# Start-up of the attention pipeline: filler matmuls for the PE clock, first Newton iteration moved to the Vector engine, key-buffer clearing and last weight split rescheduled

A Trainium2 kernel in raw Bass, reviewed for correctness before it was run.

## The reference

~~~python
import numpy as np
import jax
import jax.numpy as jnp
def _softmax(x, axis=-1):
    return jax.nn.softmax(x, axis=axis)
def _gelu(x):
    return jax.nn.gelu(x, approximate=True)
def _silu(x):
    return jax.nn.silu(x)
def _sigmoid(x):
    return jax.nn.sigmoid(x)
def _layernorm(x, axis=-1, eps=1e-05):
    m = jnp.mean(x, axis=axis, keepdims=True)
    v = jnp.var(x, axis=axis, keepdims=True)
    return (x - m) / jnp.sqrt(v + eps)
def _scatter_add(tgt, idx, src, axis=0):
    return tgt.at[idx].add(src)
def _segment_sum(src, seg, n):
    return jax.ops.segment_sum(src, seg, n)
kernel_name = 'mk_lm_tower_d1_tok_ids2048_r4_9b2d18'
def setup_inputs(seed: int=0):
    np.random.seed(seed)
    _w = jnp.asarray
    def _rec_inputs():
        import jax
        import jax.numpy as jnp
        _rk = jax.random.key(seed)
        x = jax.random.randint(jax.random.fold_in(_rk, 1), (64, 128), 0, 127998, jnp.int32)
        return x
    x = _rec_inputs()
    def _L0_tok_setup():
        import jax, jax.numpy as jnp
        import numpy as np
        VOCAB, D_MODEL, RANK = (32000, 512, 16)
        B, S = (4, 1024)
        key = jax.random.key(seed)
        k1, k2, k3, k4 = jax.random.split(key, 4)
        x = jax.random.randint(k1, (B, S), 0, VOCAB, dtype=jnp.int64)
        base_weight = jax.random.normal(k2, (VOCAB, D_MODEL), dtype=jnp.float32) * 0.02
        lora_A = jax.random.normal(k3, (RANK, VOCAB), dtype=jnp.float32) * 0.02
        lora_B = jax.random.normal(k4, (D_MODEL, RANK), dtype=jnp.float32) * 0.02
        return {'x': x, 'base_weight': base_weight, 'lora_A': lora_A, 'lora_B': lora_B}
    _L0_tok_all = _L0_tok_setup()
    _L0_tok_in = {k: v for k, v in _L0_tok_all.items() if k in ('base_weight', 'lora_A', 'lora_B')}
    del _L0_tok_all
    def _L0_attn_setup():
        import jax, jax.numpy as jnp
        import numpy as np
        import math
        D_MODEL = 512
        N_HEADS = 16
        Q_PROJ = D_MODEL // 4
        KV_PROJ = D_MODEL // 4
        DH = D_MODEL // N_HEADS
        LN_EPS = 1e-05
        def _layernorm(x, gamma, beta):
            mu = jnp.mean(x, axis=-1, keepdims=True)
            var = jnp.var(x, axis=-1, keepdims=True)
            return (x - mu) * jax.lax.rsqrt(var + LN_EPS) * gamma + beta
        key = jax.random.key(seed)
        ks = jax.random.split(key, 7)
        B, S = (2, 512)
        x = jax.random.normal(ks[0], (B, S, D_MODEL), dtype=jnp.float32)
        W_dq = 0.01 * jax.random.normal(ks[1], (D_MODEL, Q_PROJ), dtype=jnp.float32)
        W_uq = 0.01 * jax.random.normal(ks[2], (Q_PROJ, D_MODEL), dtype=jnp.float32)
        W_dkv = 0.01 * jax.random.normal(ks[3], (D_MODEL, KV_PROJ), dtype=jnp.float32)
        W_ukv = 0.01 * jax.random.normal(ks[4], (KV_PROJ, 2 * D_MODEL), dtype=jnp.float32)
        W_o = 0.01 * jax.random.normal(ks[5], (D_MODEL, D_MODEL), dtype=jnp.float32)
        q_ln_g = jnp.ones((Q_PROJ,), jnp.float32)
        q_ln_b = jnp.zeros((Q_PROJ,), jnp.float32)
        kv_ln_g = jnp.ones((KV_PROJ,), jnp.float32)
        kv_ln_b = jnp.zeros((KV_PROJ,), jnp.float32)
        return {'x': x, 'W_dq': W_dq, 'W_uq': W_uq, 'q_ln_g': q_ln_g, 'q_ln_b': q_ln_b, 'W_dkv': W_dkv, 'W_ukv': W_ukv, 'kv_ln_g': kv_ln_g, 'kv_ln_b': kv_ln_b, 'W_o': W_o}
    _L0_attn_all = _L0_attn_setup()
    _L0_attn_in = {k: v for k, v in _L0_attn_all.items() if k in ('W_dq', 'W_uq', 'q_ln_g', 'q_ln_b', 'W_dkv', 'W_ukv', 'kv_ln_g', 'kv_ln_b', 'W_o')}
    del _L0_attn_all
    def _L0_ffn_setup():
        import jax, jax.numpy as jnp
        import numpy as np
        B, S, EMB = (4, 512, 512)
        LAT, HID = (128, 256)
        E, K = (16, 8)
        SCALE = 2.5
        def _w(key, shape, fan_in):
            return jax.random.normal(key, shape, jnp.float32) * fan_in ** (-0.5)
        def _sqrelu(x):
            return jnp.square(jax.nn.relu(x))
        key = jax.random.key(seed)
        ks = jax.random.split(key, 11)
        return {'x': jax.random.normal(ks[0], (B, S, EMB), jnp.float32), 'sw1': _w(ks[1], (HID, EMB), EMB), 'swg': _w(ks[2], (HID, EMB), EMB), 'sw2': _w(ks[3], (EMB, HID), HID), 'rw1': _w(ks[4], (E, HID, LAT), LAT), 'rwg': _w(ks[5], (E, HID, LAT), LAT), 'rw2': _w(ks[6], (E, LAT, HID), HID), 'Wg': _w(ks[7], (E, EMB), EMB), 'Wdown': _w(ks[8], (LAT, EMB), EMB), 'Wup': _w(ks[9], (EMB, LAT), LAT), 'biases': jnp.zeros((E,), jnp.float32)}
    _L0_ffn_all = _L0_ffn_setup()
    _L0_ffn_in = {k: v for k, v in _L0_ffn_all.items() if k in ('sw1', 'swg', 'sw2', 'rw1', 'rwg', 'rw2', 'Wg', 'Wdown', 'Wup', 'biases')}
    del _L0_ffn_all
    return {'x': x, 'L0_tok_base_weight': _L0_tok_in['base_weight'], 'L0_tok_lora_A': _L0_tok_in['lora_A'], 'L0_tok_lora_B': _L0_tok_in['lora_B'], 'L0_attn_W_dq': _L0_attn_in['W_dq'], 'L0_attn_W_uq': _L0_attn_in['W_uq'], 'L0_attn_q_ln_g': _L0_attn_in['q_ln_g'], 'L0_attn_q_ln_b': _L0_attn_in['q_ln_b'], 'L0_attn_W_dkv': _L0_attn_in['W_dkv'], 'L0_attn_W_ukv': _L0_attn_in['W_ukv'], 'L0_attn_kv_ln_g': _L0_attn_in['kv_ln_g'], 'L0_attn_kv_ln_b': _L0_attn_in['kv_ln_b'], 'L0_attn_W_o': _L0_attn_in['W_o'], 'L0_ffn_sw1': _L0_ffn_in['sw1'], 'L0_ffn_swg': _L0_ffn_in['swg'], 'L0_ffn_sw2': _L0_ffn_in['sw2'], 'L0_ffn_rw1': _L0_ffn_in['rw1'], 'L0_ffn_rwg': _L0_ffn_in['rwg'], 'L0_ffn_rw2': _L0_ffn_in['rw2'], 'L0_ffn_Wg': _L0_ffn_in['Wg'], 'L0_ffn_Wdown': _L0_ffn_in['Wdown'], 'L0_ffn_Wup': _L0_ffn_in['Wup'], 'L0_ffn_biases': _L0_ffn_in['biases']}
def reference(x, L0_tok_base_weight, L0_tok_lora_A, L0_tok_lora_B, L0_attn_W_dq, L0_attn_W_uq, L0_attn_q_ln_g, L0_attn_q_ln_b, L0_attn_W_dkv, L0_attn_W_ukv, L0_attn_kv_ln_g, L0_attn_kv_ln_b, L0_attn_W_o, L0_ffn_sw1, L0_ffn_swg, L0_ffn_sw2, L0_ffn_rw1, L0_ffn_rwg, L0_ffn_rw2, L0_ffn_Wg, L0_ffn_Wdown, L0_ffn_Wup, L0_ffn_biases):
    import jax
    import jax.numpy as jnp
    def _L0_tok_ref(x, base_weight, lora_A, lora_B):
        import jax, jax.numpy as jnp
        import numpy as np
        VOCAB, D_MODEL, RANK = (32000, 512, 16)
        B, S = (4, 1024)
        base_out = base_weight[x]
        ar = lora_A.T[x]
        lora_out = jnp.einsum('bsr,dr->bsd', ar, lora_B)
        return base_out + lora_out
    def _L0_attn_ref(x, W_dq, W_uq, q_ln_g, q_ln_b, W_dkv, W_ukv, kv_ln_g, kv_ln_b, W_o):
        import jax, jax.numpy as jnp
        import numpy as np
        import math
        D_MODEL = 512
        N_HEADS = 16
        Q_PROJ = D_MODEL // 4
        KV_PROJ = D_MODEL // 4
        DH = D_MODEL // N_HEADS
        LN_EPS = 1e-05
        def _layernorm(x, gamma, beta):
            mu = jnp.mean(x, axis=-1, keepdims=True)
            var = jnp.var(x, axis=-1, keepdims=True)
            return (x - mu) * jax.lax.rsqrt(var + LN_EPS) * gamma + beta
        B, S, D = x.shape
        H, dh = (N_HEADS, DH)
        cq = _layernorm(x @ W_dq, q_ln_g, q_ln_b)
        Q = cq @ W_uq
        ckv = _layernorm(x @ W_dkv, kv_ln_g, kv_ln_b)
        KV = ckv @ W_ukv
        K, V = (KV[..., :D], KV[..., D:])
        q = Q.reshape(B, S, H, dh).transpose(0, 2, 1, 3)
        k = K.reshape(B, S, H, dh).transpose(0, 2, 1, 3)
        v = V.reshape(B, S, H, dh).transpose(0, 2, 1, 3)
        scores = jnp.einsum('bhqd,bhkd->bhqk', q, k) / math.sqrt(float(dh))
        causal = jnp.tril(jnp.ones((S, S), dtype=bool))
        scores = jnp.where(causal, scores, -jnp.inf)
        attn = jax.nn.softmax(scores, axis=-1)
        o = jnp.einsum('bhqk,bhkd->bhqd', attn, v)
        o = o.transpose(0, 2, 1, 3).reshape(B, S, D)
        return o @ W_o.T
    def _L0_ffn_ref(x, sw1, swg, sw2, rw1, rwg, rw2, Wg, Wdown, Wup, biases):
        import jax, jax.numpy as jnp
        import numpy as np
        B, S, EMB = (4, 512, 512)
        LAT, HID = (128, 256)
        E, K = (16, 8)
        SCALE = 2.5
        def _w(key, shape, fan_in):
            return jax.random.normal(key, shape, jnp.float32) * fan_in ** (-0.5)
        def _sqrelu(x):
            return jnp.square(jax.nn.relu(x))
        b, s, d = x.shape
        x2 = x.reshape(-1, d)
        shared = x2 @ sw1.T * _sqrelu(x2 @ swg.T) @ sw2.T
        xl = x2 @ Wdown.T
        probas = jax.nn.sigmoid(x2 @ Wg.T)
        _, idx = jax.lax.top_k(probas + biases, K)
        p = jnp.take_along_axis(probas, idx, axis=-1)
        p = p / p.sum(-1, keepdims=True) * SCALE
        T = x2.shape[0]
        w_dense = jnp.zeros((T, E), x2.dtype).at[jnp.arange(T)[:, None], idx].add(p)
        acc = jnp.zeros_like(xl)
        for e in range(E):
            ye = xl @ rw1[e].T * _sqrelu(xl @ rwg[e].T) @ rw2[e].T
            acc = acc + w_dense[:, e:e + 1] * ye
        out = shared + acc @ Wup.T
        return out.reshape(b, s, d)
    h = _L0_tok_ref(x, L0_tok_base_weight, L0_tok_lora_A, L0_tok_lora_B)
    h = h + _L0_attn_ref(_layernorm(h, axis=-1), L0_attn_W_dq, L0_attn_W_uq, L0_attn_q_ln_g, L0_attn_q_ln_b, L0_attn_W_dkv, L0_attn_W_ukv, L0_attn_kv_ln_g, L0_attn_kv_ln_b, L0_attn_W_o)
    h = h + _L0_ffn_ref(_layernorm(h, axis=-1), L0_ffn_sw1, L0_ffn_swg, L0_ffn_sw2, L0_ffn_rw1, L0_ffn_rwg, L0_ffn_rw2, L0_ffn_Wg, L0_ffn_Wdown, L0_ffn_Wup, L0_ffn_biases)
    return h
_drawn_inputs = setup_inputs
def setup_inputs(seed=0):
    import zlib
    import numpy as np
    out = dict(_drawn_inputs(seed))
    spreads = {'L0_attn_q_ln_g': (1.0, 0.6),
     'L0_attn_q_ln_b': (0.0, 0.8),
     'L0_attn_kv_ln_g': (1.0, 0.2),
     'L0_attn_kv_ln_b': (0.0, 0.1),
     'L0_ffn_biases': (0.0, 0.1)}
    factors = {'L0_attn_W_dq': 3.629, 'L0_attn_W_uq': 3.798}
    for name, (base, spread) in spreads.items():
        noise = np.random.default_rng([zlib.crc32(name.encode()), seed]).standard_normal(out[name].shape)
        drawn = base * np.exp(spread * noise) if base else spread * noise
        out[name] = jnp.asarray(drawn.astype(out[name].dtype))
    for name, factor in factors.items():
        out[name] = (out[name] * factor).astype(out[name].dtype)
    return out
~~~

## The kernel before

This version passed the check below.

Parts that the change does not touch are left out, as marked.

~~~python
import concourse.bass as bass
from concourse import mybir
from contextlib import ExitStack
from dataclasses import dataclass
F32 = mybir.dt.float32
F32R = mybir.dt.float32r
BF16 = mybir.dt.bfloat16
I32 = mybir.dt.int32
ALU = mybir.AluOpType
ACT = mybir.ActivationFunctionType
AX = mybir.AxisListType
P = 128
D = 512
DC = D // P
VOCAB, RANK = 32000, 16
HEADS = 16
DH = D // HEADS
HPC = P // DH
SEQS = 64
TILES = 4
TOK = TILES * P
GROUPS = SEQS // TILES
EPS = 1e-5
RSQRT_MAGIC = 0x5F3759DF
NEWTON_OPS = 4 + 3 * 4
MASKED = -1e30
W_DQKV = 0
W_UQ = W_DQKV + DC * 256
W_UK = W_UQ + D
W_UV = W_UK + D
W_O = W_UV + D
W_ATTN = W_O + DC * D
W_PIECES = (slice(0, W_UQ), slice(W_UQ, W_O), slice(W_O, W_ATTN))
# ... lines 34 to 36 left out
def wait_alone(engine, semaphore, value, passed):
    if not (isinstance(value, int) and value <= 0):
        engine.wait_ge(semaphore, value)
        engine.sem_inc(passed, 1)
def rsqrt_seed(dve, step, base, var, v, nhalf, bits, y):
    dve.tensor_scalar(v, var, EPS, None, ALU.add).then_inc(step, 1)
    dve.tensor_scalar(nhalf, var, EPS, -0.5, ALU.add, ALU.mult).then_inc(step, 1)
    dve.wait_ge(step, base + 1)
    dve.tensor_scalar(bits, v.bitcast(I32), 1, None, ALU.logical_shift_right).then_inc(step, 1)
    dve.wait_ge(step, base + 3)
    dve.tensor_scalar(y.bitcast(I32), bits, -1, RSQRT_MAGIC, ALU.mult, ALU.add).then_inc(step, 1)
def rsqrt_steps(pool, step, base, nhalf, t, y, passed, steps=range(3)):
    for k in steps:
        pool.wait_ge(step, base + 4 + 4 * k)
        pool.tensor_tensor(t, nhalf, y, ALU.mult).then_inc(step, 1)
        pool.wait_ge(step, base + 5 + 4 * k)
        pool.tensor_tensor(t, t, y, ALU.mult).then_inc(step, 1)
        wait_alone(pool, step, base + 6 + 4 * k, passed)
        pool.tensor_scalar(t, t, 1.5, None, ALU.add).then_inc(step, 1)
        pool.wait_ge(step, base + 7 + 4 * k)
        pool.tensor_tensor(y, y, t, ALU.mult).then_inc(step, 1)
def shift_of(pool, done, count, mean, y, t, shift, passed):
    pool.tensor_tensor(t, mean, y, ALU.mult).then_inc(done, 1)
    wait_alone(pool, done, 2 * count + 1, passed)
    pool.tensor_scalar(shift, t, -1.0, None, ALU.mult).then_inc(done, 1)
SLOTS = TILES * DC
ROW_HEADS = 2
ROW_TILES = HPC // ROW_HEADS
ROWS = P // ROW_TILES
INV_LAG, NORM_LAG = 1, 1
T_LAG, C_LAG = 3, 2
RING = 8
PV_LAGS = (6, 5, 4, 4)
TURN_FIRST, COPY_FIRST = True, False
MIDWAY = {0: (("art", 0), ("art", 1)), 2: (("q", 1),), 3: (("v", 1),), 4: (("v", 3),), 5: (("v", 0),),
          6: (("k", 2),), 7: (("q", 3), ("k", 3)), 8: (("out", 0),), 9: (("ct", 0), ("ct", 1)),
          10: (("out", 1), ("k", 0)), 11: (("xt", 0),), 12: (("out", 2), ("xt", 1)),
          13: (("out", 3), ("xt", 2)), 14: (("wd", 0), ("xt", 3)), 15: (("wd", 1), ("q", 0))}
END = {0: (("k", 1), ("q", 2)), 2: (("h", 0), ("h", 1)), 3: (("h", 2),), 4: (("v", 2),), 5: (("h", 3),)}
FRONT = ("art", "h", "xt", "wd")
STATS_AT, NORM_AT, C_NORM_AT, SPLIT_AT = (3, 6), 10, 5, 14
C_SEED_AT = 2
O_HI_AT = {0: 2, 4: 3, 7: 0, 12: 1}
O_LO_AT = {2: 2, 5: 3, 10: 0, 13: 1}
GATHER_AT, RSTD_AT, C_RSTD_AT = 8, 7, 3
INVERT_FIRST = (0, 7, 9, 10, 11, 15)
ON_DVE = (("art", 0), ("q", 2), ("v", 2), ("v", 3))
K_ON_DVE = (1, 3, 2, 2)
DRAINS = 2
ACT_AHEAD = (("art", 1), ("ct", 0), ("ct", 1), ("k", 0), ("k", 2), ("k", 3), ("q", 0), ("q", 1), ("q", 3), ("v", 1), ("wd", 0), ("wd", 1), ("xt", 1), ("xt", 2))
DVE_AHEAD = (("art", 0), ("k", 3), ("out", 3))
ACT_BEHIND = ()
DVE_BEHIND = ()
def is_turn(n, which):
    return isinstance(n, int) and n == which
def has_part(n, part, i):
    if part == "out":
        return not any(is_turn(n, k) for k in (-2, -1, 0))
    if part == "xt":
        return not any(is_turn(n, k) for k in (GROUPS - 1, GROUPS))
    if part in FRONT:
        return not any(is_turn(n, k) for k in (GROUPS - 2, GROUPS - 1, GROUPS))
    if part == "ct" or (part in "qk" and i == 0):
        return not any(is_turn(n, k) for k in (-2, GROUPS - 1, GROUPS))
    return not any(is_turn(n, k) for k in (-2, -1, GROUPS))
def uses_of(n):
    return [use for step in range(SLOTS) for use in MIDWAY.get(step, ()) + END.get(step, ())
            if has_part(n, *use)]
def midway_of(step, ahead, first):
    return [use for use in MIDWAY.get(step, ()) if (use in ahead) == first]
# ... lines 107 to 139 left out
def attention(nc, shared, w_ffn, w_gate, biases, table, tok, lora_b, w_attn, ln, h2):
    with ExitStack() as ctx:
        def sb(name, shape, dt):
            return ctx.enter_context(nc.sbuf_tensor(name, shape, dt))
        def pb(name, shape, dt):
            return ctx.enter_context(nc.psum_tensor(name, shape, dt))
        def sem(name):
            return ctx.enter_context(nc.semaphore(name))
# ... lines 148 to 232 left out
        rows_loaded = sem("rows_loaded")
        dve_passed = sem("dve_passed")
        pool_passed = sem("pool_passed")
        sp_passed = sem("sp_passed")
        block = ctx.enter_context(nc.Block())
        def full(engine, n, part, i):
            bank, before = place(n, part, i)
            engine.wait_ge(work_full[bank], before + 1)
        def empty(engine, n, part, i):
            bank, before = place(n, part, i)
            at_least(engine, work_free[bank], DRAINS * before)
        def drained(engine, n, part, i):
            bank, before = place(n, part, i)
            engine.wait_ge(work_free[bank], DRAINS * (before + 1))
        def half_drained(engine, n, part, i):
            bank, before = place(n, part, i)
            engine.wait_ge(work_free[bank], DRAINS * before + 1)
        def bank_of(n, part, i):
            return work[:, place(n, part, i)[0], :]
        def was_read(instruction, n, part, i, drains=DRAINS):
            instruction.then_inc(work_free[place(n, part, i)[0]], drains)
        def slots_of(n):
            return range(0 if any(is_turn(n, k) for k in (-2, -1, GROUPS)) else SLOTS)
        def has_slot(n, slot):
            if slot < 0:
                return not any(is_turn(n, k) for k in (-2, -1, 0))
            return slot in slots_of(n)
        @block.sync
        def _(sp):
            sp.dma_start(tok_raw[:, :], tok).then_inc(tok_loaded, 16)
            for r in range(3):
                sp.dma_start(lora_raw[r * RANK:(r + 1) * RANK, :], lora_b).then_inc(lora_loaded, 16)
            sp.dma_start(gains[:, :], ln).then_inc(loaded, 16)
            for i, cols in enumerate(W_PIECES):
                sp.dma_start(raw[i], w_attn[:, cols]).then_inc(w_loaded[i], 16)
            sp.wait_ge(lora_split, 2)
            sp.dma_start(lora_hi[RANK:2 * RANK, :].bitcast(F32),
# ... lines 270 to 278 left out
            def load_first_pieces():
                for t in (2, 3):
                    bank, before = place(GROUPS - 2, "xt", t)
                    wait_alone(sp, work_free[bank], DRAINS * (before + 1), sp_passed)
                for i in range(4):
                    sp.dma_start(piece_rows((shared.keep, shared.rows)[i // 2], i % 2),
                                 w_ffn[:, i * PIECE:(i + 1) * PIECE]).then_inc(shared.piece_loaded[i], 16)
            def turn(n, side):
                if is_turn(n, GROUPS - 2):
                    load_first_rows()
                if is_turn(n, GROUPS - 1):
                    load_first_pieces()
                if has_part(n, "h", 0):
                    for t in range(TILES):
                        bank, before = place(n, "h", t)
                        wait_alone(sp, work_free[bank], DRAINS * (before + 1), sp_passed)
                        sp.dma_start(h2[bass.ds((n + 2) * TOK + t * P, P), :],
                                     h[:, t, :]).then_inc(res_kept[t], 16)
                for i in range(TILES + 1):
                    if i < TILES and has_part(n, "out", i):
                        bank, before = place(n, "out", i)
                        wait_alone(sp, work_free[bank], DRAINS * (before + 1), sp_passed)
                        sp.dma_start(h2[bass.ds((n - 1) * TOK + i * P, P), :],
                                     res[:, i, :]).then_inc(stored[i], 16)
                    t = i - 1
                    if t >= 0 and slots_of(n):
                        if is_turn(n, 0) and t == 0:
                            sp.wait_ge(w_lo_done, len(W_PIECES))
                        wait_alone(sp, stored[t], 16 * n, sp_passed)
                        wait_alone(sp, res_kept[t], 16 * (n + 1), sp_passed)
# ... lines 309 to 313 left out
        def _(pool):
            pool.memset(ident[:, :], 0.0).then_inc(consts, 1)
            pool.memset(mask[:, :, :], 0.0).then_inc(consts, 1)
            pool.wait_ge(consts, 2)
            pool.affine_select(out=ident[:, :], in_=ident[:, :], compare_op=ALU.not_equal, fill=1.0,
                               base=0, pattern=[[-1, P]], channel_multiplier=1).then_inc(ident_done, 1)
            pool.affine_select(out=mask[:, :, :], in_=mask[:, :, :], compare_op=ALU.is_ge, fill=MASKED,
                               base=0, pattern=[[0, HPC], [-1, P]],
                               channel_multiplier=1).then_inc(ident_done, 1)
            pool.wait_ge(tok_step, 4)
# ... lines 324 to 331 left out
            def wait_gathered(g):
                for t in range(TILES):
                    pool.wait_ge(gathered[t], 16 * (g + 1))
            def newton_of(base, n):
                rsqrt_steps(pool, newton, base, nw[:, 1, 0:n], nw[:, 3, 0:n], nw[:, 4, 0:n],
                            pool_passed)
            def normalise_probs(n, s):
                pool.wait_ge(inv_done, SLOTS * n + s + 1)
                pool.tensor_tensor(probs[:, s % RING, :, :], probs[:, s % RING, :, :],
                                   inv[:, s % RING, :].rearrange("p (h o) -> p h o", o=1).to_broadcast([P, HPC, P]),
                                   ALU.mult).then_inc(probs_done, 1)
            def turn(n, side):
                for step in range(SLOTS):
                    if has_slot(n, step - NORM_LAG):
                        normalise_probs(n, step - NORM_LAG)
                    if GATHER_AT <= step < GATHER_AT + TILES and has_part(n, "h", 0) and not is_turn(n, GROUPS - 3):
                        if step == GATHER_AT:
                            wait_gathered(n + 2)
                            drained(pool, n, "h", TILES - 1)
                            pick(n + 3)
                        gather(n + 3, step - GATHER_AT)
                        if is_turn(n, -2) and step == GATHER_AT:
                            pool.wait_ge(w_lo_done, len(W_PIECES))
                            pool.memset(k_diag[:, :, :, :, :], 0.0).then_inc(k_zeroed, 1)
                    if step == RSTD_AT and has_part(n, "xt", 0):
                        newton_of(2 * NEWTON_OPS * (n + 2), TILES)
                    if step == C_RSTD_AT and has_part(n, "ct", 0):
                        newton_of(2 * NEWTON_OPS * (n + 1) + NEWTON_OPS, 2 * TILES)
            pick(0)
            for t in range(TILES):
                gather(0, t)
            for n in range(-2, GROUPS + 1):
                turn(n, n % 2)
        @block.tensor
        def _(pe):
            def split_matmul(out, lhs, rhs, first, last):
                (a_hi, a_lo), (b_hi, b_lo) = lhs, rhs
                pe.matmul(out, a_hi, b_hi, start=first, stop=False)
                pe.matmul(out, a_hi, b_lo, start=False, stop=False)
                return pe.matmul(out, a_lo, b_hi, start=False, stop=last)
            def wts(col, n):
                return w_hi[:, col:col + n], w_lo[:, col:col + n]
            def pair(hi, lo, i, lo_, hi_):
                return hi[:, i, lo_:hi_], lo[:, i, lo_:hi_]
            def ar_turn(n, j):
                if j == 0:
                    pe.wait_ge(ar_split, 3 * (n + 3))
                bank = bank_of(n, "art", j)
                for t in (2 * j, 2 * j + 1):
                    mm = pe.transpose(bank[:, (t % 2) * P:(t % 2 + 1) * P].bitcast(F32R),
                                      ar[:, t, :], ident_r[:, :])
                return mm
            def embed(n, t):
                if t % 2 == 0:
                    drained(pe, n, "art", t // 2)
                if is_turn(n, -2) and t == 0:
                    pe.wait_ge(lora_placed, 16)
                return pe.matmul(bank_of(n, "h", t), arT[:, t * P:(t + 1) * P], lora_hi[:, :],
                                 start=True, stop=True)
            def x_turn(n, t):
                pe.wait_ge(xn_done, TILES * (n + 2) + t + 1)
                bank = bank_of(n, "xt", t)
                for m in range(DC):
                    mm = pe.transpose(bank[:, m * P:(m + 1) * P], xn[:, t, m * P:(m + 1) * P],
                                      ident[:, :])
                return mm
            def down(n, j):
                bank = bank_of(n, "wd", j)
                if is_turn(n, -2) and j == 0:
                    pe.wait_ge(w_lo_done, 1)
                for t in (2 * j, 2 * j + 1):
                    drained(pe, n, "xt", t)
                    for m in range(DC):
                        mm = split_matmul(bank[:, (t % 2) * 256:(t % 2 + 1) * 256],
                                          pair(xT_hi, xT_lo, m, t * P, (t + 1) * P),
                                          wts(W_DQKV + m * 256, 256), m == 0, m == DC - 1)
                return mm
            def c_turn(n, j):
                pe.wait_ge(c_done, n + 2)
                bank = bank_of(n, "ct", j)
                for t in range(TILES):
                    mm = pe.transpose(bank[:, t * P:(t + 1) * P], c[:, t, j * P:(j + 1) * P],
                                      ident[:, :])
                return mm
            def up(n, part, i):
                if is_turn(n, -1):
                    pe.wait_ge(w_lo_done, 2)
                elif is_turn(n, 0) and part == "v":
                    pe.wait_ge(w_lo_done, len(W_PIECES))
                if i == 0 and part != "v":
                    pe.wait_ge(cT_lo_done, 2 * (n + 1) + (1 if part == "q" else 2))
                if part == "v":
                    a, b = pair(cT_hi, cT_lo, 1, i * P, (i + 1) * P), wts(W_UV, D)
                else:
                    a = wts((W_UQ if part == "q" else W_UK) + i * P, P)
                    b = pair(cT_hi, cT_lo, int(part == "k"), 0, TOK)
                return split_matmul(bank_of(n, part, i), a, b, True, True)
            def out_proj(n, side, t, chunks=range(DC)):
                if not is_turn(n, GROUPS):
                    pe.wait_ge(oT_lo_done, DC * n)
                for m in chunks:
                    if is_turn(n, GROUPS):
                        pe.wait_ge(oT_lo_done, DC * (n - 1) + m + 1)
                    mm = split_matmul(bank_of(n, "out", t),
                                      pair(oT_hi[:, 1 - side], oT_lo[:, 1 - side], m, t * P, (t + 1) * P),
                                      wts(W_O + m * D, D), m == 0, m == DC - 1)
                return mm
            def scores(n, s):
                m, t = divmod(s, TILES)
                if t == 0:
                    drained(pe, n - (m == 0), "q", m)
                    drained(pe, n - (m == 0), "k", m)
                at_least(pe, exp_done, SLOTS * n + s - 2)
                banks = ps_s[:, (s // 2) % 2]
                for x in range(ROW_TILES):
                    pe.matmul(banks[:, x, :, :, :], ident_b[:, :], mask[:, :, :], start=True, stop=False,
                              skip_group_check=True)
                for i in range(2):
                    for x in range(ROW_TILES):
                        rows = slice(x * ROWS, (x + 1) * ROWS)
                        mm = pe.matmul(banks[:, x, i, :, :], qT[rows, m, (t + i) * P:(t + i + 1) * P],
                                       k_diag[rows, m, t + i, :, :], start=False, stop=True,
                                       skip_group_check=True)
                mm.then_inc(scores_full, 2)
            def probs_turn(n, s):
                pe.wait_ge(probs_done, SLOTS * n + s + 1)
                at_least(pe, pT_done, SLOTS * n + s)
                for j in range(HPC):
                    mm = pe.transpose(ps_t[:, j * P:(j + 1) * P], probs[:, s % RING, j, :], ident[:, :])
                mm.then_inc(pT_full, 1)
            def heads_out(n, s):
                m, t = divmod(s, TILES)
                if m == 0:
                    drained(pe, n, "v", t)
                if t == 0:
                    at_least(pe, oT_lo_done, DC * n + m)
                pe.wait_ge(pT_done, SLOTS * n + s + 1)
                for j in range(HPC):
                    f = (m % DC) * P + j * DH
                    mm = pe.matmul(ps_o[j * DH:(j + 1) * DH, t * P:(t + 1) * P],
                                   v[:, t, f:f + DH], pT[:, s % 4, j * P:(j + 1) * P],
                                   start=True, stop=True)
                mm.then_inc(o_full, 1)
            def work_on(n, side, uses):
                for part, i in uses:
                    if has_part(n, part, i):
                        empty(pe, n, part, i)
                        if part == "art":
                            mm = ar_turn(n, i)
                        elif part == "h":
                            mm = embed(n, i)
                        elif part == "xt":
                            mm = x_turn(n, i)
                        elif part == "wd":
                            mm = down(n, i)
                        elif part == "ct":
                            mm = c_turn(n, i)
                        elif part == "out" and is_turn(n, GROUPS) and i < 2:
                            mm = out_proj(n, side, i, range(2, DC))
                        elif part == "out":
                            mm = out_proj(n, side, i)
                        else:
                            mm = up(n, part, i)
                        mm.then_inc(work_full[place(n, part, i)[0]], 1)
            def turn(n, side):
                for step in range(SLOTS):
                    if step > 0 and step % 2 == 0 and has_slot(n, step):
                        scores(n, step)
                    if TURN_FIRST and has_slot(n, step - T_LAG):
                        probs_turn(n, step - T_LAG)
                    if is_turn(n, GROUPS) and step < 2:
                        empty(pe, n, "out", step)
                        out_proj(n, side, step, range(2))
                    work_on(n, side, MIDWAY.get(step, ()))
                    if not TURN_FIRST and has_slot(n, step - T_LAG):
                        probs_turn(n, step - T_LAG)
                    for s in range(step - max(PV_LAGS), step - min(PV_LAGS) + 1):
# ... lines 509 to 517 left out
        def _(act):
# ... lines 519 to 539 left out
            def k_copy(n, i):
                if is_turn(n, -1):
                    act.wait_ge(k_zeroed, 1)
                for j in range(K_ON_DVE[i], HPC):
                    op = act.activation(k_diag[j * DH:(j + 1) * DH, i, :, j % ROW_HEADS, :],
# ... lines 545 to 557 left out
            def pT_copy(n, s):
                act.wait_ge(pT_full, SLOTS * n + s + 1)
                at_least(act, o_full, SLOTS * n + s - 3)
                act.activation(pT[:, s % 4, :], ps_t[:, :], ACT.Copy).then_inc(pT_done, 1)
            def o_hi(n, side, m):
                side = side if m < 2 else 1 - side
                if m == 0 and has_part(n - 1, "out", TILES - 1):
                    full(act, n - 1, "out", TILES - 1)
                act.wait_ge(o_full, SLOTS * (n - (m >= 2)) + TILES * (m + 1))
                act.activation(oT_hi[:, side, m, :], ps_o[:, :], ACT.Copy).then_inc(oT_hi_done, 1)
            def read_work(n, uses):
                for part, i in uses:
# ... lines 570 to 609 left out
        def _(dve):
            def split_weights(i):
                cols = W_PIECES[i]
                dve.wait_ge(w_hi_done, i + 1)
                dve.tensor_tensor(w_lo[:, cols], raw[i], w_hi[:, cols].bitcast(F32),
                                  ALU.subtract).then_inc(w_lo_done, 1)
            def split_ar(g):
                for t in range(TILES):
# ... lines 618 to 626 left out
                was_read(dve.tensor_tensor(h[:, t, :], gath[:, t, 0:D], bank_of(n, "h", t), ALU.add),
                         n, "h", t)
            def h_stat(n, t):
                if has_part(n, "h", t):
                    drained(dve, n, "h", t)
                else:
                    dve.wait_ge(rows_loaded, 16)
                dve.bn_stats(stats[:, t, :], h[:, t, :]).then_inc(h_stats, 1)
            def h_moment(g):
                for t in range(TILES):
                    wait_alone(dve, h_stats, TILES * g + t + 1, dve_passed)
                    dve.bn_aggr(moments[:, t, :], stats[:, t, :]).then_inc(h_moments, 1)
            def seed_of(base, var, n):
                rsqrt_seed(dve, newton, base, var, nw[:, 0, 0:n], nw[:, 1, 0:n],
                           nw[:, 2, 0:n].bitcast(I32), nw[:, 4, 0:n])
            def h_seed(g):
                dve.wait_ge(h_moments, TILES * (g + 1))
                seed_of(2 * NEWTON_OPS * g, moments[:, :, 1], TILES)
            def c_seed(g):
                dve.wait_ge(c_moments, 2 * TILES * (g + 1))
                seed_of(2 * NEWTON_OPS * g + NEWTON_OPS, cmoments[:, :, 1], 2 * TILES)
            def normalise(g):
                dve.wait_ge(newton, 2 * NEWTON_OPS * g + NEWTON_OPS)
                for t in range(TILES):
                    dve.tensor_scalar(xn[:, t, :], h[:, t, :], moments[:, t, 0:1], nw[:, 4, t:t + 1],
                                      ALU.subtract, ALU.mult).then_inc(xn_done, 1)
            def x_lo(n, t):
                dve.wait_ge(xT_hi_done, TILES * (n + 2) + t + 1)
                was_read(dve.tensor_tensor(xT_lo[:, :, t * P:(t + 1) * P],
                                           bank_of(n, "xt", t).rearrange("p (m k) -> p m k", m=DC),
                                           xT_hi[:, :, t * P:(t + 1) * P].bitcast(F32),
                                           ALU.subtract), n, "xt", t)
            def c_moment(n, j):
                drained(dve, n, "wd", j)
# ... lines 661 to 663 left out
                for i in range(4):
                    wait_alone(dve, c_stats, 8 * (n + 2) + 4 * j + i + 1, dve_passed)
                    dve.bn_aggr(cmoments[:, 4 * j + i, :], cstats[:, 4 * j + i, :]).then_inc(c_moments, 1)
            def c_norm(n):
                dve.wait_ge(newton, 2 * NEWTON_OPS * (n + 2))
                for a in range(2 * TILES):
                    part = c[:, a // 2, (a % 2) * P:(a % 2 + 1) * P]
                    op = dve.tensor_scalar(part, part, cmoments[:, a, 0:1], nw[:, 4, a:a + 1],
                                           ALU.subtract, ALU.mult)
                op.then_inc(c_done, 1)
            def c_gain(n, j):
                if j == 1:
                    full(dve, n, "ct", j)
                else:
                    half_drained(dve, n, "ct", j)
                was_read(dve.tensor_scalar(cT[:, j, :], bank_of(n, "ct", j), gains[:, 2 * j:2 * j + 1],
                                           gains[:, 2 * j + 1:2 * j + 2], ALU.mult, ALU.add), n, "ct", j, 1)
# ... lines 681 to 692 left out
            def k_copy(n, i):
                full(dve, n, "k", i)
                if is_turn(n, -1):
                    dve.wait_ge(k_zeroed, 1)
                for j in range(K_ON_DVE[i]):
                    op = dve.tensor_copy(k_diag[j * DH:(j + 1) * DH, i, :, j % ROW_HEADS, :],
# ... lines 699 to 705 left out
            def row_max(g, s):
                dve.wait_ge(scores_full, SLOTS * g + s + 2)
                b = (s // 2) % 2
                dve.tensor_reduce(nmax[:, b, :, :, :].rearrange("p x i y -> p (x i y)"),
                                  ps_s[:, b, :, :, :, :].rearrange("p x i y k -> p (x i y) k"), AX.X, ALU.max,
                                  negate=True).then_inc(max_done, 2)
            def invert_total(n, s):
                dve.wait_ge(exp_done, SLOTS * n + s + 1)
# ... lines 714 to 751 left out
            def turn(n, side):
                front, rows = has_part(n, "xt", 0), has_part(n, "ct", 0)
                for step in range(SLOTS):
                    if step in INVERT_FIRST and has_slot(n, step - INV_LAG):
                        invert_total(n, step - INV_LAG)
                    if step > 0 or not is_turn(n, -2):
                        read_work(n - (step == 0), end_of(step - 1, DVE_BEHIND, False))
                    read_work(n, midway_of(step, DVE_AHEAD, True))
                    if step in O_LO_AT and has_slot(n, 0 if O_LO_AT[step] < 2 else -1):
                        o_lo(n, side, O_LO_AT[step])
                    if step % 2 == 0 and has_slot(n, step):
                        row_max(n, step)
                    if step > 0 or not is_turn(n, -2):
                        read_work(n - (step == 0), end_of(step - 1, DVE_BEHIND, True))
                    if rows and ("ct", 1) in END.get(step - 1, ()):
                        c_lo(n, 0)
                        c_lo(n, 1)
                    read_work(n, midway_of(step, DVE_AHEAD, False))
                    if rows and ("ct", 1) in MIDWAY.get(step, ()):
                        c_lo(n, 0)
                        c_lo(n, 1)
                    if rows and step == C_SEED_AT:
                        c_seed(n + 1)
                    if rows and step == C_NORM_AT:
                        c_norm(n)
                    if step not in INVERT_FIRST and has_slot(n, step - INV_LAG):
                        invert_total(n, step - INV_LAG)
                    if front:
                        if step == SPLIT_AT and is_turn(n, GROUPS - 2):
                            prepare_gate()
                        elif step == SPLIT_AT and not is_turn(n, GROUPS - 3):
                            split_ar(n + 3)
                        if step == STATS_AT[0]:
                            h_stat(n, 0)
                            h_stat(n, 1)
                        if step == STATS_AT[1]:
                            h_stat(n, 2)
                            h_stat(n, 3)
                            h_moment(n + 2)
                            h_seed(n + 2)
                            if is_turn(n, -2):
                                split_weights(2)
                        if step == NORM_AT:
                            normalise(n + 2)
            dve.memset(ar[:, :, :].bitcast(F32), 0.0).then_inc(ar_zeroed, 1)
            dve.wait_ge(tok_loaded, 16)
            dve.tensor_scalar(tok_neg[:, :], tok_raw[:, :], 0, VOCAB, ALU.is_lt, ALU.mult).then_inc(tok_step, 1)
            dve.wait_ge(tok_step, 1)
            dve.tensor_tensor(tok_fix[:, :], tok_raw[:, :], tok_neg[:, :], ALU.add).then_inc(tok_step, 1)
            dve.wait_ge(tok_step, 2)
            dve.tensor_scalar(tok_fix[:, :], tok_fix[:, :], 0, VOCAB - 1, ALU.max, ALU.min).then_inc(tok_step, 2)
            dve.wait_ge(ar_zeroed, 1)
            dve.wait_ge(lora_loaded, 48)
            dve.tensor_copy(lora_hi[:, :], lora_raw[:, :]).then_inc(lora_split, 1)
            dve.wait_ge(lora_split, 1)
            dve.tensor_tensor(lora_lo[:, :], lora_raw[:, :], lora_hi[:, :].bitcast(F32),
                              ALU.subtract).then_inc(lora_split, 1)
            dve.wait_ge(ident_done, 2)
            dve.tensor_copy(ident_r[:, :], ident[:, :]).then_inc(ident_conv, 1)
            dve.tensor_copy(ident_b[:, :], ident[:, :]).then_inc(ident_conv, 1)
            split_weights(0)
            split_weights(1)
            dve.wait_ge(loaded, 16)
            split_ar(0)
            for n in range(-2, GROUPS + 1):
                turn(n, n % 2)
LAT, HID, EXPERTS, TOP = 128, 256, 16, 8
HC = HID // P
ROUTE_SCALE = 2.5
TAKEN = -1e30
F_DOWN = 0
F_S1 = F_DOWN + DC * LAT
F_SG = F_S1 + DC * HID
F_S2 = F_SG + DC * HID
F_UP = F_S2 + HC * D
F_EXP = F_UP + D
E_COLS = 2 * HID + HC * LAT
W_FFN = F_EXP + EXPERTS * E_COLS
PIECE = 1024
PIECES = W_FFN // PIECE
EARLY_PIECES = PIECES // 2
V_XT, V_LOGITS, V_XL, V_LT, V_WT, V_OUT = 0, 4, 5, 6, 7, 8
TURN_USES = 12
FIRST_USES = 4
UNITS = 2 * EXPERTS
ALL_UNITS = UNITS + HC
Y_LAG = 3
T_SLOTS = 4
U_BANKS = 3
F_STATS, F_MOMENTS, F_SEED, F_RSTD, F_SHIFT, F_XN, F_XT = (
    (3, 5, 7, 9), 10, 11, (12, 13, 14), 15, (17, 18, 19, 20), (20, 23, 26, 29))
F_SPLIT = range(2, 2 + 2 * (PIECES - EARLY_PIECES), 2)
def ffn_phase(nc, h2, w_ffn, w_gate, biases, w_rows, out):
    with ExitStack() as ctx:
        def sb(name, shape, dt):
            return ctx.enter_context(nc.sbuf_tensor(name, shape, dt))
        def sem(name):
            return ctx.enter_context(nc.semaphore(name))
# ... lines 850 to 859 left out
def experts(nc, shared, h2, w_ffn, w_rows, out):
    with ExitStack() as ctx:
        def sb(name, shape, dt):
            return ctx.enter_context(nc.sbuf_tensor(name, shape, dt))
        def pb(name, shape, dt):
            return ctx.enter_context(nc.psum_tensor(name, shape, dt))
        def sem(name):
            return ctx.enter_context(nc.semaphore(name))
# ... lines 868 to 930 left out
        ROUTE_OPS = 2 + 2 * TILES + 5
# ... lines 932 to 1056 left out
        def _(pe):
# ... lines 1058 to 1116 left out
            def first_products(g, n):
# ... lines 1118 to 1120 left out
                split_matmul(ps_g[:, (HC + n) % 2, :], wts(F_EXP + e * E_COLS + HID + j * P, P),
                             xl, True, True).then_inc(g_full, 1)
                u_left(pe, g, HC + n)
                split_matmul(ps_u[:, u_bank(HC + n), :], wts(F_EXP + e * E_COLS + j * P, P),
                             xl, True, True).then_inc(u_full, 1)
            def second_product(g, n):
                e, j = divmod(n, HC)
# ... lines 1128 to 1133 left out
            def output(g, half, i):
# ... lines 1135 to 1142 left out
                split_matmul(work[:, k % 2, :], (acc_hi[:, i * P:(i + 1) * P], acc_lo[:, i * P:(i + 1) * P]),
                             wts(F_UP, D), False, True).then_inc(work_full[k % 2], 1)
            def group(g, more):
                half = front_half(g + 1)
# ... lines 1147 to 1293 left out
        def _(dve):
            def x_moments_of(g, part):
# ... lines 1296 to 1298 left out
                else:
                    for i in range(TILES):
                        wait_alone(dve, x_stats, TILES * (g - 1) + i + 1, dve_passed)
                        dve.bn_aggr(moments[:, i, :], stats[:, i, :]).then_inc(x_moments, 1)
            def x_seed(g):
# ... lines 1304 to 1309 left out
            def x_shift(g):
                dve.wait_ge(newton, NEWTON_OPS * g)
                at_least(dve, x_done, TILES * (g - 1))
                shift_of(dve, shift_done, g - 1, moments[:, :, 0], nw[:, 4, :], nw[:, 3, :], shift[:, :],
# ... lines 1314 to 1324 left out
            def routing(g, half):
# ... lines 1326 to 1330 left out
                def done(n):
                    dve.wait_ge(route_step, base + n)
                r = [route[:, i, :, :] for i in range(6)]
                drained(dve, half, V_LT)
# ... lines 1335 to 1338 left out
                for i in range(TILES):
                    wait_alone(dve, route_step, base + 2, dve_passed)
                    did(dve.max(top[:, i, :], route[:, 2, i, :]))
                for i in range(TILES):
                    wait_alone(dve, route_step, base + 3 + i, dve_passed)
                    did(dve.match_replace(route[:, 3, i, :], top[:, i, :], route[:, 2, i, :], TAKEN))
                done(10)
# ... lines 1346 to 1436 left out
_F = "L0_ffn_"
_A = "L0_attn_"
def _chunks(w):
    return w.reshape(w.shape[0] // P, P, w.shape[1]).transpose(1, 0, 2).reshape(P, -1)
def build(nc, table, tok, lora_b, w_attn, ln, w_ffn, w_gate, biases, out):
    h2 = nc.dram_tensor("h2", [GROUPS * TOK, D], F32, kind="Internal").ap()
    attention_phase(nc, table, tok, lora_b, w_attn, ln, h2)
    w_rows = nc.dram_tensor("w_rows", [GROUPS * EXPERTS, TOK], F32, kind="Internal").ap()
    ffn_phase(nc, h2, w_ffn, w_gate, biases, w_rows, out)
def kernel(**inputs):
# ... lines 1447 to 1469 left out
    for name, array in laid_out.items():
        array = np.ascontiguousarray(array)
        arrays["in_" + name] = array
        args.append(nc.dram_tensor("in_" + name, array.shape, mybir.dt.from_np(array.dtype),
                                   kind="ExternalInput").ap())
    out = nc.dram_tensor("out_0", (SEQS * P, D), F32, kind="ExternalOutput").ap()
# ... lines 1476 to 1479 left out
~~~

## The change

The change shortens the first turns of the attention phase. Filler matmuls into idle PSUM banks keep the tensor array busy in turns -1 and 0, so that its clock does not fall back. The first reciprocal square root runs wholly on the Vector engine, which avoids a hand-over to GpSimd. Clearing `k_diag` moves ahead of the turns, and the split of the output-projection weights moves to turn 0, with its wait placed at the first `out_proj`.

~~~diff
--- before.py
+++ after.py
@@ -72,8 +72,9 @@
           6: (("k", 2),), 7: (("q", 3), ("k", 3)), 8: (("out", 0),), 9: (("ct", 0), ("ct", 1)),
           10: (("out", 1), ("k", 0)), 11: (("xt", 0),), 12: (("out", 2), ("xt", 1)),
           13: (("out", 3), ("xt", 2)), 14: (("wd", 0), ("xt", 3)), 15: (("wd", 1), ("q", 0))}
 END = {0: (("k", 1), ("q", 2)), 2: (("h", 0), ("h", 1)), 3: (("h", 2),), 4: (("v", 2),), 5: (("h", 3),)}
+AWAKE = {("ct", 0): 10, ("k", 0): 8, ("xt", 0): 4}
 FRONT = ("art", "h", "xt", "wd")
 STATS_AT, NORM_AT, C_NORM_AT, SPLIT_AT = (3, 6), 10, 5, 14
 C_SEED_AT = 2
 O_HI_AT = {0: 2, 4: 3, 7: 0, 12: 1}
@@ -250,8 +251,10 @@
         def bank_of(n, part, i):
             return work[:, place(n, part, i)[0], :]
         def was_read(instruction, n, part, i, drains=DRAINS):
             instruction.then_inc(work_free[place(n, part, i)[0]], drains)
+        def before_softmax(n):
+            return is_turn(n, -2)
         def slots_of(n):
             return range(0 if any(is_turn(n, k) for k in (-2, -1, GROUPS)) else SLOTS)
         def has_slot(n, slot):
             if slot < 0:
@@ -349,18 +352,17 @@
                             wait_gathered(n + 2)
                             drained(pool, n, "h", TILES - 1)
                             pick(n + 3)
                         gather(n + 3, step - GATHER_AT)
-                        if is_turn(n, -2) and step == GATHER_AT:
-                            pool.wait_ge(w_lo_done, len(W_PIECES))
-                            pool.memset(k_diag[:, :, :, :, :], 0.0).then_inc(k_zeroed, 1)
-                    if step == RSTD_AT and has_part(n, "xt", 0):
+                    if step == RSTD_AT and has_part(n, "xt", 0) and not before_softmax(n):
                         newton_of(2 * NEWTON_OPS * (n + 2), TILES)
                     if step == C_RSTD_AT and has_part(n, "ct", 0):
                         newton_of(2 * NEWTON_OPS * (n + 1) + NEWTON_OPS, 2 * TILES)
             pick(0)
             for t in range(TILES):
                 gather(0, t)
+            pool.wait_ge(w_lo_done, 2)
+            pool.memset(k_diag[:, :, :, :, :], 0.0).then_inc(k_zeroed, 1)
             for n in range(-2, GROUPS + 1):
                 turn(n, n % 2)
         @block.tensor
         def _(pe):
@@ -415,10 +417,8 @@
                 return mm
             def up(n, part, i):
                 if is_turn(n, -1):
                     pe.wait_ge(w_lo_done, 2)
-                elif is_turn(n, 0) and part == "v":
-                    pe.wait_ge(w_lo_done, len(W_PIECES))
                 if i == 0 and part != "v":
                     pe.wait_ge(cT_lo_done, 2 * (n + 1) + (1 if part == "q" else 2))
                 if part == "v":
                     a, b = pair(cT_hi, cT_lo, 1, i * P, (i + 1) * P), wts(W_UV, D)
@@ -426,8 +426,10 @@
                     a = wts((W_UQ if part == "q" else W_UK) + i * P, P)
                     b = pair(cT_hi, cT_lo, int(part == "k"), 0, TOK)
                 return split_matmul(bank_of(n, part, i), a, b, True, True)
             def out_proj(n, side, t, chunks=range(DC)):
+                if is_turn(n, 1) and t == 0:
+                    pe.wait_ge(w_lo_done, len(W_PIECES))
                 if not is_turn(n, GROUPS):
                     pe.wait_ge(oT_lo_done, DC * n)
                 for m in chunks:
                     if is_turn(n, GROUPS):
@@ -471,11 +473,18 @@
                     mm = pe.matmul(ps_o[j * DH:(j + 1) * DH, t * P:(t + 1) * P],
                                    v[:, t, f:f + DH], pT[:, s % 4, j * P:(j + 1) * P],
                                    start=True, stop=True)
                 mm.then_inc(o_full, 1)
+            def keep_awake(bank, count):
+                for k in range(count):
+                    pe.matmul(bank, ident_b[:, :], mask[:, :, :], start=True, stop=True)
             def work_on(n, side, uses):
                 for part, i in uses:
                     if has_part(n, part, i):
+                        if is_turn(n, -1) and (part, i) in AWAKE:
+                            keep_awake(ps_t[:, :], AWAKE[part, i])
+                        if is_turn(n, 0) and part == "h":
+                            keep_awake(ps_o[:, :], 2)
                         empty(pe, n, part, i)
                         if part == "art":
                             mm = ar_turn(n, i)
                         elif part == "h":
@@ -638,11 +647,15 @@
                     dve.bn_aggr(moments[:, t, :], stats[:, t, :]).then_inc(h_moments, 1)
             def seed_of(base, var, n):
                 rsqrt_seed(dve, newton, base, var, nw[:, 0, 0:n], nw[:, 1, 0:n],
                            nw[:, 2, 0:n].bitcast(I32), nw[:, 4, 0:n])
+            def newton_of(base, n):
+                rsqrt_steps(dve, newton, base, nw[:, 1, 0:n], nw[:, 3, 0:n], nw[:, 4, 0:n], dve_passed)
             def h_seed(g):
                 dve.wait_ge(h_moments, TILES * (g + 1))
                 seed_of(2 * NEWTON_OPS * g, moments[:, :, 1], TILES)
+                if before_softmax(g - 2):
+                    newton_of(2 * NEWTON_OPS * g, TILES)
             def c_seed(g):
                 dve.wait_ge(c_moments, 2 * TILES * (g + 1))
                 seed_of(2 * NEWTON_OPS * g + NEWTON_OPS, cmoments[:, :, 1], 2 * TILES)
             def normalise(g):
@@ -788,12 +801,12 @@
                             h_stat(n, 2)
                             h_stat(n, 3)
                             h_moment(n + 2)
                             h_seed(n + 2)
-                            if is_turn(n, -2):
-                                split_weights(2)
                         if step == NORM_AT:
                             normalise(n + 2)
+                        if is_turn(n, 0) and step == 1:
+                            split_weights(2)
             dve.memset(ar[:, :, :].bitcast(F32), 0.0).then_inc(ar_zeroed, 1)
             dve.wait_ge(tok_loaded, 16)
             dve.tensor_scalar(tok_neg[:, :], tok_raw[:, :], 0, VOCAB, ALU.is_lt, ALU.mult).then_inc(tok_step, 1)
             dve.wait_ge(tok_step, 1)
~~~

## The check

The check is the build for the chip, then a run in the instruction-level simulator with its race detector on. The run must end, and the outputs must be finite and agree with the reference within bounds. The ways it can end:

A. it passes
B. a data race: two accesses to the same memory (SBUF, PSUM or DRAM) that nothing orders, a PSUM bank conflict among them
C. a semaphore race: a wait that different increments can meet, or an increment or clear that is not ordered with a wait and can change what the wait sees
D. deadlock or hang: instructions wait on each other for ever, whether the build finds the cycle, the simulator stops, or the run times out
E. NaN or inf turns up in an output or on the way
F. wrong values: finite, but they differ from the reference by more than the check allows
G. a read of memory that was never written or still holds another tile's data, or an access out of bounds
H. the build refuses the kernel: no space, an operand or instruction that the hardware rules do not allow, or a check of the builder such as low-precision accumulation
I. the chip stops the program with an error

## The review, before the run

**Storage of the raw weights (least trust).** `split_weights(2)` now runs at DVE turn 0, step 1, so `raw[2]` must stay intact until then. Its allocation is left out.
- The visible evidence is SP's `sp.wait_ge(w_lo_done, len(W_PIECES))` before the first `res` load, which is kept. Piece 2 is 2048 fp32 columns, and `res` is `TILES*D` = 2048 columns, an exact fit.
- The `k_diag` memset now waits for `w_lo_done` 2, which is safe if only pieces 0 and 1 lie there. If piece 2 shared `k_diag` or `probs`, this would be a race. The specific value 2 suggests that the layout was consulted.

**Order of the memset.** DVE reaches `w_lo_done` 2 in its preamble, after `ident_done`, `tok_step` and the lora work. Pool supplies `ident_done` before it blocks. `split_ar(0)` follows on DVE and needs only the gathers that Pool has already issued. No cycle is visible. `k_zeroed` still guards both `k_copy` routines in turn -1.

**W_O readers.** Only `out_proj` reads that slice. Parts `out` are absent in turns -2, -1 and 0, so the first use is ("out",0) at step 8 of turn 1, where `pe.wait_ge(w_lo_done, len(W_PIECES))` now stands. The `w_hi` slice is covered too, since DVE waits for `w_hi_done` 3 before its subtract. The wait removed from `up` guarded nothing that `up` reads, because pieces 0 and 1 are awaited in turns -2 and -1.

**SP in turn 0.** It stores the four `h` tiles, drained at DVE steps 2 to 5, then waits for `w_lo_done` 3, which DVE posts at step 1. DVE needs no `res` before turn 1, so there is no deadlock.

**Newton counts.** `NEWTON_OPS` is 16. For g=0 the seed adds 4 and DVE's three rounds add 12, so `normalise(0)` meets its wait for 16.
- Pool skips exactly n=-2 through `before_softmax(n)`, and DVE runs exactly g=0 through `before_softmax(g - 2)`.
- In turn -1, `c_seed(0)` takes `newton` from 16 to 20, Pool waits for 20 and brings it to 32, and `h_seed(1)` starts at base 32. Totals are unchanged.
- Each dependent step on DVE has its own wait (base+4, +5, +6, +7 and so on), so reads after writes are ordered. The operations are the same fp32 ones.
- `nw` is reused in `c_seed(0)` only after `normalise(0)`, behind DVE's wait on `c_moments`, whose increments come from DVE instructions after `normalise(0)`.

**Filler into `ps_t`, turn -1.** 10, 8 and 4 matmuls run before ct0, k0 and xt0. No slot exists in turn -1, and the first `probs_turn` is at step 3 of turn 0 on the same engine. The transposes overwrite all four 128-column blocks before `pT_full`. No other engine reads the bank earlier.

**Filler into `ps_o`, turn 0.** Two matmuls run before each `h`, at steps 2, 2, 3 and 5. With `PV_LAGS` (6,5,4,4), `heads_out` for slots 0, 1 and 2 lands at step 6 and slot 3 at step 7, so no result is overwritten. ACT first reads `ps_o` at step 7 after `o_full` 4. `o_hi` for chunks 2 and 3 should have no work in turn 0, because `has_slot(0, -1)` is false.

**Filler operands.** `ident_b` and `mask` are complete before DVE leaves its preamble (`dve.wait_ge(ident_done, 2)`). PE has since waited on `ar_split` and `xn_done` from later DVE work. The output is 512 fp32 columns, one bank, and `mask` has 4×128 columns. `scores` already pairs this operand with an output of another shape. Each filler starts and stops its own group, so no accumulation is left open. Values are 0 or -1e30, which are finite.

**Gathers.** `gather(1)` still follows `wait_gathered(0)` and the drain of `h` tile 3. Losing Pool's Newton step in turn -2 removes no needed order.

Chances: A 0.84, B 0.07, C 0.01, D 0.02, E 0.01, F 0.02, G 0.01, H 0.02, I 0.00.
Forecast: A.

## The result

The version passed the check. It also gave the right result on a Trainium2 chip.

## An earlier try

An earlier version of this change deadlocked:

~~~text
DeadlockException: Deadlock detected!
simulate(): machine quiescent with 29 timeline(s) still parked — deadlock:
  core 0 I-16482: parked on SemWait { wait: SyncWait { sync_type: semaphore, id: 181, ant_name: Some("piece_lo"), wait_mode: sem_ge_imm, wait_value: Some(11), wait_reg: None }, receive_overhead_ns: 0 }
  core 0 I-16896: parked on SemWait { wait: SyncWait { sync_type: semaphore, id: 205, ant_name: Some("t_hi_done"), wait_mode: sem_ge_imm, wait_value: Some(13), wait_reg: None }, receive_overhead_ns: 35 }
  core 0 I-16898: parked on DeviceAcquire { device: Engine { engine: Pool, component: WAIT_STAGE }, role: OTHER, parts: DeviceParts { mask: 65535, mode: 0 } }
  core 0 I-16900: parked on DeviceAcquire { device: Engine { engine: Pool, component: WAIT_STAGE }, role: OTHER, parts: DeviceParts { mask: 65535, mode: 0 } }
  core 0 I-16902: parked on DeviceAcquire { device: Engine { engine: Pool, component: WAIT_STAGE }, role: OTHER, parts: DeviceParts { mask: 65535, mode: 0 } }
  core 0 I-16904: parked on DeviceAcquire { device: Engine { engine: Pool, component: WAIT_STAGE }, role: OTHER, parts: DeviceParts { mask: 65535, mode: 0 } }
[cut]
~~~

From that version to this one:

~~~diff
--- before.py
+++ after.py
@@ -847,19 +847,19 @@
 TURN_USES = 12
 FIRST_USES = 4
 UNITS = 2 * EXPERTS
 ALL_UNITS = UNITS + HC
 Y_LAG = 3
 T_SLOTS = 4
 U_BANKS = 3
 F_STATS, F_MOMENTS, F_SEED, F_RSTD, F_SHIFT, F_XN, F_XT = (
     (3, 5, 7, 9), 10, 11, (12, 13, 14), 15, (17, 18, 19, 20), (20, 23, 26, 29))
-F_SPLIT = (4, 7, 10, 12, 15, 18, 20, 23)
+F_SPLIT = range(2, 2 + 2 * (PIECES - EARLY_PIECES), 2)
 def ffn_phase(nc, h2, w_ffn, w_gate, biases, w_rows, out):
     with ExitStack() as ctx:
         def sb(name, shape, dt):
             return ctx.enter_context(nc.sbuf_tensor(name, shape, dt))
         def sem(name):
             return ctx.enter_context(nc.semaphore(name))
         shared = Shared(
             rows=sb("rows", [P, TILES, D], F32), keep=sb("keep", [P, TILES, D], F32),
             res=sb("res", [P, TILES, D], F32), xT_hi=sb("xT_hi", [P, DC, TOK], F32R),
~~~

## Which parts matter

Each of these was run through the same check:

- the change without its part at lines 363 to 420 (from `for n in range(-2, GROUPS + 1):`) of the kernel before: deadlocked ("DeadlockException: Deadlock detected! / simulate(): machine quiescent with 29 timeline(s) still parked — deadlock: /   core 0 I-13249: parked on SemWait { wait: SyncWait { sync_type: semaphore, id: 134, ant_name: Some("k_zeroed"), wait_mode: sem_ge_imm, wait_value: Some(1), wait_reg: None }, receive_overhead_ns: 7 }")

## Why

The change moves the last increment of `w_lo_done`, so every wait on that semaphore had to be right in its new setting. In the printed code three engines wait on it.

**Pool.** `pool.wait_ge(w_lo_done, 2)` stands before the turns. DVE posts 2 in its own preamble, by `split_weights(0)` and `split_weights(1)`. What DVE needs from Pool by then, `ident_done` 2, comes earlier in Pool's code.

A slip here would have stalled the kernel (not run). Had the clear stayed at step 8 of turn -2 with a wait for 3, Pool could not reach its `c` iterations at step 3 of turn -1. DVE's `c_norm`, at step 5 of turn -1, would wait for those iterations. The third increment comes later on DVE, at step 1 of turn 0, so the cycle would close there at the latest.

**The run with a part left out.** It dropped the new `memset` of `k_diag`, with its wait, while the old one was already gone. The part left out also covers lines 419 and 420, so the run put back the wait for 3 in `up`; that wait stands in turn 0, later than the one that parked. It parked on `k_zeroed` at 1. That is a wait with no increment left in the program, not a cycle. It shows that the new `memset` is the only source for the two `k_copy` routines, which wait in turn -1. It does not test the value 2.

**PE.** `out` is absent in turns -2, -1 and 0, so its first use is ("out", 0) at step 8 of turn 1. The new wait in `out_proj` stands there, ahead of the first read of the `W_O` columns. The wait that follows, `pe.wait_ge(oT_lo_done, DC * n)`, probably implies it already, since DVE makes `oT_lo` after step 1 of turn 0. No run without the explicit wait is shown.

**SP.** `sp.wait_ge(w_lo_done, len(W_PIECES))` in turn 0 is unchanged. DVE posts 3 at step 1 of turn 0 and needs no `res` tile before that. `front` is true in turn 0, so the guarded call does run. The layout of `raw[2]` is left out. The clean race detector and the right values together indicate that nothing overwrote it before it was read, although it lived longer.

**Newton counts.** For group 0, DVE adds 4 in the seed and 12 in the three rounds, which meets the wait for 16 in `normalise(0)`. Pool skips only n = -2 and DVE runs only g = 0, through the same `before_softmax`. Pool then starts from 16 with `c` and waits for 20. An offset slip could give a second increment of the same counts, a wait met too early or a wait never met (not run).

**Fillers.** Turn -1 sends 10, 8 and 4 matmuls into `ps_t`, at steps 9, 10 and 11. The first `probs_turn` is at step 3 of turn 0, on the same engine, and its transposes overwrite all 512 columns. Turn 0 sends two before each of four `h` uses into `ps_o`, issued by step 5. The first `heads_out` falls at step 6 and uses `start=True`.

As the Trainium skill states in "PSUM — Partial Sum Buffer", a first matmul clears the written-bits of its whole bank in the quadrants it touches. A filler inside an open group, such as one in `ps_s` after a score matmul has added to the mask, would break a sum, with no error from the chip (not run). Neither bank has an open group here.

**The earlier try.** The only difference from that version is `F_SPLIT`, in the expert phase. Both forms hold eight steps: the failing one ran from 4 to 23, and the restored one runs 2, 4, up to 16. The first parked wait printed is on `piece_lo` 11. If each piece adds one, that is the third late piece, whose step is 10 in the failing list and 6 here. The waiting and splitting code is left out. Waiter and holder therefore cannot be placed in code order.

## On a chip

The run on a Trainium2 chip gave the right result, but nothing shown says that the fillers keep the array clock up. The Trainium skill's page "TensorE: Matmul & The Clock Gate" says the clock follows activity in a free-running window of about 3.4 µs, so the gain depends on real timing that a correctness pass does not measure.

## The review in hindsight

The forecast was right. The deciding step was to follow three waits on `w_lo_done` to their first need: Pool at 2 in the preamble, `out_proj` at step 8 of turn 1, and SP in turn 0. The review named the storage of `raw[2]` as the weakest place, and that layout is indeed not visible. The passing run, with right values and a clean race detector, closed it.

There is one small flaw. The review says the `h` tiles are "drained at DVE steps 2 to 5". Those are the steps at which PE issues them. DVE reads them through `end_of(step - 1, ...)`, one step later, at 3, 3, 4 and 6. The conclusion stands, because `split_weights(2)` at step 1 precedes all of them.

The review also took the explicit wait in `out_proj` as the guard of the `W_O` columns, without remarking that the `oT_lo_done` wait that follows it probably covers the same order.

## What to carry to other kernels

When the last increment of a semaphore moves later, list every wait on its full count and place each one against the new position. When an initialisation is moved, check that its semaphore is still raised to the counts that its waits expect; the run without the new `memset` parked on `k_zeroed`. Re-timing a list of split steps can deadlock even when the number of steps stays the same, as the earlier `F_SPLIT` did.
